# A change to a kernel

A Trainium2 kernel in raw Bass. Each change is traced through the code before it is run; then its result is given, and at the end why.

## The inputs

From the reference program:

~~~python
kernel_name = 'mk_conv_seq_d4_conv_nchw256_r4_f172ab'
~~~

The reference program's inputs, by name, type and shape:

~~~text
x: float32 [8, 64, 16, 16]
L0_conv_Wq: float32 [8, 64]
L0_conv_bq: float32 [8]
L0_conv_Wk: float32 [8, 64]
L0_conv_bk: float32 [8]
L0_conv_Wv: float32 [32, 64]
L0_conv_bv: float32 [32]
L0_conv_Wo: float32 [64, 32]
L0_conv_bo: float32 [64]
L0_conv_gamma: float32 [1]
L1_conv_Wq: float32 [8, 64]
L1_conv_bq: float32 [8]
L1_conv_Wk: float32 [8, 64]
L1_conv_bk: float32 [8]
L1_conv_Wv: float32 [64, 64]
L1_conv_bv: float32 [64]
L2_conv_gamma0: float32 [64]
L2_conv_beta0: float32 [64]
L2_conv_w0: float32 [64, 64, 3, 3]
L2_conv_gamma1: float32 [64]
L2_conv_beta1: float32 [64]
L2_conv_w1: float32 [64, 64, 3, 3]
L3_conv_weight: float32 [4, 4, 16]
L3_conv_bias: float32 [4, 16]
~~~

## The kernel

This version passes the check below. Parts that the changes do not touch are left out, as marked.

~~~python
from contextlib import ExitStack
import concourse.bass as bass
import numpy as np
from concourse import mybir
F32 = mybir.dt.float32
F16 = mybir.dt.float16
BF16 = mybir.dt.bfloat16
U32 = mybir.dt.uint32
ALU = mybir.AluOpType
ACT = mybir.ActivationFunctionType
AX = mybir.AxisListType
P = 128
B, C, H, W = 8, 64, 16, 16
G = 2
PAIRS = B // G
N = H * W
CH = N // P
FREE = PAIRS * N
LAYERS = 2
ITERS = LAYERS * PAIRS
CQ = C // 8
CV = C // 2
PARTS = ((0, 0), (0, 1), (1, 0), (1, 1), (0, 2), (2, 0), (1, 2), (2, 1))
SPLIT = 3
BLOCK = 32
PART_ROWS = (0, 64, 96)
TAPS = 9
HALF = 512
Q = 4
CJ = C // Q
NTOT = B * N
BN_EPS = 1e-5
M2 = 2
WARM = (4, 6, 2, 4, 1, 15)
LEAD = 5
WARM_START = (6, 5, 4)
E_MIN = 3.2e-19
FP16_ROOM = 128.0
(P_BQK0, P_BQK1, P_GAMMA, P_BO, P_BV0, P_BV1, P_BNG0, P_BNB0, P_BNG1, P_BNB1,
 P_BIAS3) = range(11)
P_W3 = 11
P_COLS = P_W3 + Q * Q
K_ID = 0
K_M2 = K_ID + P
K_FIRST = K_M2 + 1
K_AVG = K_FIRST
K_DIF = K_AVG + P
K_REP = K_DIF + P
K_ONES = K_REP + P
K_MASKJ = K_ONES + P
K_HOT = K_MASKJ + C
K_EXPO = K_HOT + Q
K_EPSN = K_EXPO + Q
K_OWN = K_EPSN + Q * Q
K_COLS = K_OWN + G * P
A_P0, A_V0, A_O0, A_P1, A_V1 = (P * n for n in range(5))
A_COLS = 5 * P
def constants():
# ... lines 59 to 74 left out
    for g in range(G):
        k[:, K_OWN + g * P:K_OWN + (g + 1) * P] = same_c * (part[:, None] // C == g)
    return k
def selectors():
    out = np.zeros((P, 3, P), np.float16)
    out[:, 0] = np.eye(P)
    for g in range(G):
        for n, pair in enumerate(PARTS):
            for o in range(2):
                for ch in range(CQ):
                    row = PART_ROWS[pair[o]] + (o * G + g) * CQ + ch
                    out[row, 1 + o, g * C + n * CQ + ch] = 1.0
    return out
def build(nc, x, attn_w, params, consts, select, conv_w, out):
    with ExitStack() as ctx:
        def sb(name, shape, dt=F32):
            return ctx.enter_context(nc.sbuf_tensor(name, shape, dt))
        def sem(name):
            return ctx.enter_context(nc.semaphore(name))
# ... lines 94 to 103 left out
        qk = sb("qk", [P, ITERS, 2, N], BF16)
        vt = sb("vt", [P, 2, CH, P])
        negmax = sb("negmax", [P, 2, G * CH])
        total = sb("total", [P, 2, G * CH])
        lntot = sb("lntot", [P, 2, G * CH])
        shift = sb("shift", [P, 2, CH, P])
        shift_t = sb("shift_t", [P, 2, N], BF16)
        ones16 = sb("ones16", [P, P], BF16)
        probs = sb("probs", [P, 2, G, CH, N])
        stats = [sb(f"stats{n}", [P, 6 * k]) for n, k in ((0, PAIRS), (1, PAIRS))]
        mv = [sb(f"mv{n}", [P, 2]) for n in range(2)]
# ... lines 115 to 150 left out
        hot01 = [sb(f"hot01{n}", [P, Q]) for n in range(2)]
        tt = sb("tt", [P, Q, 2 * Q])
        upd = sb("upd", [P, Q, 2 * Q])
        inv = sb("inv", [P, Q - 1])
        piv = sb("piv", [P, 1])
        prod = sb("prod", [P, Q, Q])
        coef = sb("coef", [P, Q])
        final_w = sb("final_w", [P, Q, CJ])
        res = sb("res", [P, FREE])
        both = ctx.enter_context(nc.psum_tensor("both", [P, 2, HALF], F32))
        banks = [both[:, n - 2] if n in (2, 3) else
                 ctx.enter_context(nc.psum_tensor(f"bank{n}", [P, HALF], F32)) for n in range(8)]
        GROUPS = 6 * PAIRS
        pb_rep, pb_v, pb_pv = banks[0], banks[1], banks[3]
        pb_rows = pb_v[:, N:2 * N]
        pb_s, pb_t = [banks[n] for n in (2, 4, 5)], banks[6:8]
        pb_conv = [[banks[n] for n in ns] for ns in ((0, 1, 4, 5), (6, 7, 2, 0))]
        pb_small = banks[3]
        pb_e = banks[0]
        pb_yt = banks[4:8]
        pb_gram = banks[1]
        pb_out = [[banks[n] for n in ns] for ns in ((6, 7), (4, 5), (2, 0), (6, 7))]
        PIECES = tuple((k, first) for k in (0, 2) for first in (0, P))
        pb_warm = banks[6]
        pb_q = banks[1]
        pb_mean = banks[7]
        R_COL = 64
        pb_taps = banks[7][:, N:N + C]
        pb_pivot = banks[1][:, N:N + 1]
        pb_bias = banks[4]
        pb_means = banks[2]
        x_in = [sem(f"x_in{n}") for n in range(PAIRS)]
        p0_in, vo0_in, aw1_in = sem("p0_in"), sem("vo0_in"), sem("aw1_in")
        prm_in, id_in, half_in, kst_in = sem("prm_in"), sem("id_in"), sem("half_in"), sem("kst_in")
        cw_in = [sem(f"cw_in{n}") for n in range(2)]
        wv0_mm, wv0_set, const0_set = sem("wv0_mm"), sem("wv0_set"), sem("const0_set")
        gbo_set = sem("gbo_set")
        proj_mm, part0_out = sem("proj_mm"), sem("part0_out")
        part1_out, part2_out = sem("part1_out"), sem("part2_out")
        rep_mm, qk_out, k0_out = sem("rep_mm"), sem("qk_out"), sem("k0_out")
        v_mm, v_out = sem("v_mm"), sem("v_out")
        s_mm, max_out = sem("s_mm"), sem("max_out")
        total_out, ln_out, shift_out = sem("total_out"), sem("ln_out"), sem("shift_out")
        shift0_out, shift1_out = sem("shift0_out"), sem("shift1_out")
        rows_mm, rows_out = sem("rows_mm"), sem("rows_out")
        shift_set, ones16_set = sem("shift_set"), sem("ones16_set")
        pow2_out = sem("pow2_out")
# ... lines 198 to 227 left out
        res_act, res_dve = sem("res_act"), sem("res_dve")
        dmean_out = sem("dmean_out")
        hot = kst[:, K_HOT:K_HOT + Q]
        block = ctx.enter_context(nc.Block())
        def x_of(i):
            lay, b = divmod(i, PAIRS)
            return xs[lay][:, b * N:(b + 1) * N]
        def wait_x(eng, i):
            if i < PAIRS:
                eng.wait_ge(x_in[i], 16)
            else:
                eng.wait_ge(x_out, i - PAIRS + 1)
        def mixed(i):
            return pb_pv[:, 0:N] if i < ITERS - 1 else pb_rep[:, 0:N]
        def lanes(g):
            return slice(g * C, (g + 1) * C)
        def quarter(q):
            return slice(q * N, (q + 1) * N)
        def proj(i):
            return {1: banks[7], 3: pb_v}.get(i, pb_pv)[:, N:2 * N]
        def bias_of(i):
            return P_BQK0 if i < PAIRS else P_BQK1
        def tops(t):
            return t.bitcast(BF16)[:, 1::2]
        def shifts_of(i, part):
            return shift[:, i % 2].rearrange("p u (g c) -> p g u c", g=G)[:, :, :, part]
        def shift_tops(i, part):
            view = shift[:, i % 2].bitcast(BF16)
            return view.rearrange("p u (g c) -> p g u c", g=G)[:, :, :, 2 * part + 1]
        def kept(d, size):
            return slice(max(0, -d), size - max(0, d))
        def shifted(d, size):
            return slice(max(0, d), size + min(0, d))
        def result(n, g):
            first = n * N + g * P
            return res[:, first:first + P]
        def img(ap):
            return ap.rearrange("p (r w) -> p r w", r=H)
        @block.sync
        def _(sp):
# ... lines 268 to 284 left out
        def _(pool):
            nc.gpsimd.memset(shift[:], 0.0).then_inc(shift_set, 1)
            nc.gpsimd.memset(ones16[:], 1.0).then_inc(ones16_set, 1)
            def parts1(i):
                pool.wait_ge(part0_out, i + 1)
                pool.wait_ge(part1_out, i)
                some = cut[PART_ROWS[1]:P, i]
                nc.gpsimd.tensor_tensor(some, some, tops(some), ALU.subtract).then_inc(part1_out, 1)
            def parts2(i):
                pool.wait_ge(part1_out, i + 1)
                pool.wait_ge(part2_out, i)
                some = cut[PART_ROWS[2]:P, i]
                nc.gpsimd.tensor_tensor(some, some, tops(some), ALU.subtract).then_inc(part2_out, 1)
            def shifts(i):
                pool.wait_ge(ln_out, i + 1)
                if i == 0:
                    pool.wait_ge(shift_set, 1)
                if i >= 2:
                    pool.wait_ge(rows_mm, i - 1)
                nc.gpsimd.tensor_tensor(shifts_of(i, 0), negmax[:, i % 2].rearrange("p (g u) -> p g u", g=G),
                                        lntot[:, i % 2].rearrange("p (g u) -> p g u", g=G),
# ... lines 306 to 348 left out
            def tap_values(n):
                pool.wait_ge(sign_out, n + 1)
                pool.wait_ge(pow2_out, 1)
                nc.gpsimd.tensor_scalar(taps[n][:], sign[n][:], pow2[:, n:n + 1], 1.0,
                                        ALU.mult, ALU.mult).then_inc(taps_out, 1)
                pool.wait_ge(taps_out, n + 1)
# ... lines 355 to 397 left out
            def power(j):
                nc.gpsimd.tensor_tensor(roots[:, j:j + 1], pivot[:, j:j + 1], kst[:, K_EXPO + j:K_EXPO + j + 1],
                                        ALU.pow).then_inc(root_out, 1)
                pool.wait_ge(root_out, j + 1)
# ... lines 402 to 407 left out
        def _(act):
            act.dma_start(aw[:, A_P0:A_V0], attn_w[:, A_P0:A_V0]).then_inc(p0_in, 16)
            act.dma_start(aw[:, A_V0:A_P1], attn_w[:, A_V0:A_P1]).then_inc(vo0_in, 16)
            nc.scalar.preload_act_table_set("natural_log_exp_and_others")
            act.wait_ge(prm_in, 16)
            def first_bias():
                nc.scalar.activation(gbo[:], prm[:, P_BO:P_BO + 1], ACT.Identity,
                                     scale=prm[:, P_GAMMA:P_GAMMA + 1]).then_inc(gbo_set, 1)
            def value_weights():
                act.wait_ge(wv0_mm, 1)
                nc.scalar.activation(wv0[:], pb_e[:, 0:P], ACT.Identity,
                                     scale=prm[:, P_GAMMA:P_GAMMA + 1]).then_inc(wv0_set, 1)
            def value_bias():
                act.wait_ge(gbo_set, 1)
                nc.scalar.activation(const0[:], pb_e[:, P:P + 1], ACT.Identity, scale=prm[:, P_GAMMA:P_GAMMA + 1],
                                     bias=gbo[:]).then_inc(const0_set, 1)
            def totals(i, g, halves=range(CH)):
                if i >= 2:
                    act.wait_ge(shift_out, i - 1)
                act.wait_ge(max_out, 2 * i + g + 1)
                for t in halves:
                    n = g * CH + t
                    part = pb_s[(2 * i + g) % 3][:, t * N:(t + 1) * N]
                    nc.scalar.activation(part, part, ACT.Exp,
                                         bias=negmax[:, i % 2, n:n + 1],
                                         accum_out=total[:, i % 2, n:n + 1]).then_inc(total_out, 1)
            def logs(i):
                act.wait_ge(total_out, 4 * i + 4)
                nc.scalar.activation(lntot[:, i % 2, :], total[:, i % 2, :], ACT.Ln).then_inc(ln_out, 1)
            def signs(n):
                act.wait_ge(cw_in[n], 16)
                nc.scalar.activation(sign[n][:], cw[n][:], ACT.Sign).then_inc(sign_out, 1)
            def exps(i, images=range(G)):
                if i >= 2:
                    act.wait_ge(pv_mm, i - 1)
                for g in images:
                    act.wait_ge(t_mm, 2 * i + g + 1)
                    nc.scalar.activation(probs[:, i % 2, g], pb_t[g][:].rearrange("p (t n) -> p t n", t=CH),
                                         ACT.Exp).then_inc(exp_out, 1)
            def shift_rows(i):
                act.wait_ge(rows_mm, i + 1)
                if i >= 2:
                    act.wait_ge(t_mm, 2 * (i - 1))
                nc.scalar.activation(shift_t[:, i % 2, :], pb_rows, ACT.Identity).then_inc(rows_out, 1)
            first_bias()
            act.wait_ge(rep_mm, 1)
            nc.scalar.activation(qk[:, 0, 1], pb_s[2][:, 0:N], ACT.Identity).then_inc(k0_out, 1)
            totals(0, 0)
            totals(0, 1)
            logs(0)
            totals(1, 0)
            shift_rows(0)
            totals(1, 1, range(0, 1))
            value_weights()
            totals(1, 1, range(1, 2))
            value_bias()
            logs(1)
            exps(0)
            totals(2, 0)
            totals(2, 1, range(0, 1))
            shift_rows(1)
            totals(2, 1, range(1, 2))
            logs(2)
            exps(1)
            totals(3, 0)
            shift_rows(2)
            totals(3, 1)
            logs(3)
            exps(2)
            shift_rows(3)
            totals(4, 0)
            totals(4, 1, range(0, 1))
            exps(3)
            totals(4, 1, range(1, 2))
            logs(4)
            totals(5, 0)
            totals(5, 1)
            logs(5)
            shift_rows(4)
            exps(4)
            totals(6, 0)
            shift_rows(5)
            totals(6, 1)
            exps(5, range(0, 1))
            logs(6)
            exps(5, range(1, 2))
            totals(7, 0)
            shift_rows(6)
            totals(7, 1)
            logs(7)
            exps(6)
            shift_rows(7)
            exps(7)
            signs(0)
            signs(1)
            act.wait_ge(last_stats, 1)
            nc.scalar.activation(xs[LAYERS][:, quarter(PAIRS - 1)], mixed(ITERS - 1), ACT.Identity).then_inc(x_last, 1)
            act.wait_ge(x_last, 1)
            for n in range(2):
                if n == 1:
                    act.wait_ge(tap_mm, 1)
                    nc.scalar.activation(tap_all[:], pb_taps, ACT.Identity).then_inc(tap_sum_out, 1)
                act.wait_ge(var_out, n + 1)
                nc.scalar.activation(lnvar[n][:], mv[n][:, 1:2], ACT.Ln).then_inc(lnvar_out, 1)
# ... lines 512 to 530 left out
                if n == 0:
                    act.wait_ge(e_mm, 1)
                    nc.scalar.activation(emean[:], pb_mean[:, 0:2], ACT.Identity).then_inc(emean_out, 1)
            act.wait_ge(pivot_mm, 1)
            act.wait_ge(pivot_set, 2)
            nc.scalar.activation(npre[:], pb_pivot, ACT.Identity, scale=nscale[:],
                                 bias=nxm[:]).then_inc(pre_out, 1)
            act.wait_ge(pre_out, 1)
            for q in range(0, PAIRS, 2):
                nc.scalar.activation(xc[:, quarter(q)], xs[LAYERS][:, quarter(q)], ACT.Identity,
                                     bias=npre[:]).then_inc(xc_out, 1)
            for q in range(PAIRS - 1):
                act.wait_ge(yt_mm, q + 1)
                nc.scalar.activation(yt[:, 2 * q:2 * q + 2],
                                     pb_yt[q][:, 0:2 * P].rearrange("p (k g c) -> p k g c", k=2, g=G),
                                     ACT.Identity).then_inc(yt_out, 1)
            act.wait_ge(sum_mm, 1)
            nc.scalar.activation(dmean[:], pb_bias[:, 0:1], ACT.Identity, scale=-2.0 / NTOT).then_inc(dmean_out, 1)
            act.wait_ge(dmean_out, 1)
            for q in range(2):
                nc.scalar.activation(zc[:, quarter(q)], yc[:, quarter(q)], ACT.Identity,
                                     bias=dmean[:]).then_inc(zc_out, 1)
            for n in range(2):
                act.wait_ge(root_out, n + 1)
                if n:
                    act.wait_ge(hot_out, 1)
                nc.scalar.activation(hot01[n][:], hot01[0][:] if n else hot, ACT.Identity,
                                     scale=roots[:, n:n + 1]).then_inc(hot_out, 1)
            act.wait_ge(pivot_out, Q - 1)
# ... lines 560 to 562 left out
            for q in range(2, PAIRS):
                nc.scalar.activation(zc[:, quarter(q)], yc[:, quarter(q)], ACT.Identity,
                                     bias=dmean[:]).then_inc(zc_out, 1)
            for n in range(len(PIECES)):
                act.wait_ge(fin_mm, 2 * n + 1)
                nc.scalar.activation(result(n, 0), pb_out[n][0][:, 0:P], ACT.Identity,
                                     bias=prm[:, P_BIAS3:P_BIAS3 + 1]).then_inc(res_act, 1)
        @block.tensor
        def _(pe):
            mm = nc.tensor.matmul
            ident = kst[:, K_ID:K_ID + P]
            def value_weights():
                pe.wait_ge(vo0_in, 16)
                pe.wait_ge(prm_in, 16)
                pe.wait_ge(qk_out, 3)
                mm(pb_e[:, 0:P], aw[0:C, A_V0:A_V0 + P], aw[0:C, A_O0:A_O0 + P], start=True, stop=True)
                mm(pb_e[:, P:P + 1], aw[0:C, A_O0:A_O0 + P], prm[0:C, P_BV0:P_BV0 + 1],
                   start=True, stop=True).then_inc(wv0_mm, 1)
            one = nc.const_aps.tensor(1.0, (P, 1), BF16)
            filler, filled = one.to_broadcast([P, P]), one.to_broadcast([P, HALF])
            def keep_warm(count, bank=pb_warm):
                for _ in range(count):
                    for h in range(2):
                        mm(bank[lanes(h)], filler[:, lanes(h)], filled, start=True, stop=True)
            def project(i):
                wait_x(pe, i)
                if i in (0, PAIRS):
                    pe.wait_ge(p0_in if i == 0 else aw1_in, 16)
                if i >= 2:
                    pe.wait_ge(part0_out, i - 1 if i < PAIRS else i)
                w = A_P0 if i < PAIRS else A_P1
                for h in range(2):
                    last = mm(proj(i)[lanes(h)], aw[:, w + h * C:w + (h + 1) * C], x_of(i), start=True, stop=True)
                last.then_inc(proj_mm, 1)
            def replicate(i):
                pe.wait_ge(part2_out, i + 1)
                if i == 0:
                    pe.wait_ge(half_in, 16)
                else:
                    pe.wait_ge(qk_out, i)
                    pe.wait_ge(k0_out, 1)
                if i == 3:
                    pe.wait_ge(const0_set, 1)
                for o in range(2):
                    for h in range(2):
                        to = pb_s[2][lanes(h), 0:N] if i == 0 and o == 1 else pb_rep[lanes(h), o * N:(o + 1) * N]
                        last = mm(to, half[:, 1 + o, lanes(h)], tops(cut[:, i]),
                                  start=True, stop=True)
                last.then_inc(rep_mm, 1)
            def values(i, rows_done):
                wait_x(pe, i)
                if i >= 1:
                    pe.wait_ge(v_out, i)
                pe.wait_ge(rows_out, rows_done)
                if i == 0:
                    pe.wait_ge(wv0_set, 1)
                wv = wv0[:] if i < PAIRS else aw[:, A_V1:A_V1 + P]
                for t in range(CH):
                    for h in range(2):
                        cols = t * P + h * C
                        last = mm(pb_v[lanes(h), t * P:(t + 1) * P], x_of(i)[:, cols:cols + C], wv,
                                  start=True, stop=True)
                last.then_inc(v_mm, 1)
            def scores(i):
                pe.wait_ge(qk_out, i + 1)
                if i == 0:
                    pe.wait_ge(k0_out, 1)
                for g in range(G):
                    unit = 2 * i + g
                    if unit >= 3:
                        pe.wait_ge(total_out, CH * (unit - 2))
                for t in range(CH):
                    for g in range(G):
                        rows = slice(C * g, C * (g + 1))
                        last = mm(pb_s[(2 * i + g) % 3][:, t * N:(t + 1) * N], qk[rows, i, 0, t * P:(t + 1) * P],
                                  qk[rows, i, 1, :], start=True, stop=True)
                        if t == CH - 1:
                            last.then_inc(s_mm, 1)
            def scores_t(i):
                if i == 0:
                    pe.wait_ge(part0_out, 2)
                    pe.wait_ge(ones16_set, 1)
                else:
                    pe.wait_ge(exp_out, 2 * i)
                for t in range(CH):
                    for g in range(G):
                        rows = slice(C * g, C * (g + 1))
                        mm(pb_t[g][:, t * N:(t + 1) * N], qk[rows, i, 1, t * P:(t + 1) * P],
                           qk[rows, i, 0, :], start=(t == 0), stop=False, skip_group_check=True)
            def add_shifts(i):
                pe.wait_ge(rows_out, i + 1)
                for g in range(G):
                    rows = slice(C * g, C * (g + 1))
                    mm(pb_t[g][:].rearrange("p (t n) -> p t n", t=CH), ones16[rows, :],
                       shift_t[rows, i % 2, :].unsqueeze(1).to_broadcast([C, CH, N]),
                       start=False, stop=True, skip_group_check=True).then_inc(t_mm, 1)
            def shifts_to_rows(i, values_done):
                pe.wait_ge(shift_out, i + 1)
                if i == 0:
                    pe.wait_ge(part0_out, PAIRS)
                if i >= 1:
                    pe.wait_ge(v_out, values_done)
                    pe.wait_ge(rows_out, i)
                tops = shift[:, i % 2].bitcast(BF16)
                for u in range(CH):
                    for h in range(2):
                        last = mm(pb_rows[lanes(h), u * P:(u + 1) * P], tops[:, u, P * h + 1:P * (h + 1):2],
                                  half[:, 0, :], start=True, stop=True)
                last.then_inc(rows_mm, 1)
            def last_shortcut():
                pe.wait_ge(base_out, 1)
                pe.wait_ge(id_in, 16)
                pe.wait_ge(qk_out, ITERS)
                for h in range(2):
                    mm(mixed(ITERS - 1)[lanes(h)], ident[:, lanes(h)], base[:], start=True, stop=False,
                       skip_group_check=True)
            def mix(i):
                pe.wait_ge(v_out, i + 1)
                if i < ITERS - 1:
                    pe.wait_ge(part0_out, min(max(i + 4, PAIRS), ITERS))
                    if i >= 1:
                        pe.wait_ge(x_out, i)
                for g in range(G):
                    pe.wait_ge(exp_out, 2 * i + g + 1)
                    for t in range(CH):
                        last = mm(mixed(i)[g * C:(g + 1) * C], vt[:, i % 2, t, g * C:(g + 1) * C],
                                  probs[:, i % 2, g, t, :], start=(t == 0 and i < ITERS - 1), stop=(t == CH - 1),
                                  skip_group_check=(i == ITERS - 1))
                last.then_inc(pv_mm, 1)
            keep_warm(WARM_START[0], pb_t[0])
            project(0)
            project(1)
            replicate(0)
            project(2)
            project(3)
            scores(0)
            scores_t(0)
            replicate(1)
            pe.wait_ge(part0_out, 3)
            keep_warm(WARM_START[1], pb_pv)
            scores(1)
            replicate(2)
            keep_warm(WARM_START[2], pb_pv)
            shifts_to_rows(0, 0)
            value_weights()
            scores(2)
            add_shifts(0)
            values(0, 1)
            replicate(3)
            values(1, 1)
            mix(0)
            shifts_to_rows(1, 2)
            scores_t(1)
            scores(3)
            add_shifts(1)
            project(4)
            values(2, 2)
            scores_t(2)
            shifts_to_rows(2, 3)
            mix(1)
            replicate(4)
            add_shifts(2)
            project(5)
            values(3, 3)
            scores(4)
            scores_t(3)
            shifts_to_rows(3, 4)
            mix(2)
            replicate(5)
            add_shifts(3)
            project(6)
            scores(5)
            mix(3)
            values(4, 4)
            replicate(6)
            project(7)
            shifts_to_rows(4, 5)
            scores_t(4)
            scores(6)
            add_shifts(4)
            values(5, 5)
            shifts_to_rows(5, 6)
            replicate(7)
            scores_t(5)
            add_shifts(5)
            scores(7)
            mix(4)
            last_shortcut()
            shifts_to_rows(6, 6)
            scores_t(6)
            add_shifts(6)
            values(6, 7)
            mix(5)
            shifts_to_rows(7, 7)
            scores_t(7)
            add_shifts(7)
            values(7, 8)
            mix(6)
            mix(7)
            def combine(n, some):
                cols = slice(some.start * 6, some.stop * 6)
                for other in range(2):
                    for g in range(G):
                        h = 1 - g if other else g
                        own = K_OWN + g * P + h * C
                        last = mm(both[lanes(h), 1 - other, cols], kst[lanes(g), own:own + C],
                                  stats[n][lanes(g), cols], start=True, stop=True)
                if some.stop == PAIRS:
                    last.then_inc(comb_mm, 1)
            order = [4] + [k for k in range(TAPS) if k != 4]
            def inputs_ready(n, q, part):
                if part == 1:
                    pe.wait_ge(lo_out, n * PAIRS + q + 1)
                elif q < 2:
                    pe.wait_ge(hi_act, 2 * n + q + 1)
                else:
                    pe.wait_ge(hi_dve, 2 * n + q - 1)
            def conv_tap(n, q, part, k):
# ... lines 781 to 784 left out
                for g in range(G):
                    to = 1 - g if q % 2 else g
                    last = mm(img(pb_conv[n][q][lanes(to), 0:N])[:, kept(dy, H), kept(dx, W)],
                              taps[n][lanes(g), tap, :],
                              (hi, lo)[part][n][lanes(g), q, shifted(dy, H), shifted(dx, W)],
                              start=(part == 0 and k == 0), stop=(part == 1 and k == TAPS - 1),
                              skip_group_check=True)
                if part == 1 and k == TAPS - 1:
                    last.then_inc(conv_mm, 1)
            def conv_steps(n, steps):
                runs = [[(q, part, k) for q in range(first, PAIRS, 2) for part in range(2) for k in range(TAPS)]
                        for first in range(2)]
                for at in steps:
                    if at < len(runs[0]):
                        conv_tap(n, *runs[0][at])
                    if at >= LEAD:
                        conv_tap(n, *runs[1][at - LEAD])
            STEPS = 2 * 2 * TAPS + LEAD
            def transposed(q):
                pe.wait_ge(yc_out, q + 1)
                for k in range(2):
                    col = (2 * q + k) * P
                    last = nc.tensor.transpose(pb_yt[q][:, k * P:(k + 1) * P], yc[:, col:col + P], ident)
                last.then_inc(yt_mm, 1)
            def gram(q):
                if q == PAIRS - 1:
                    pe.wait_ge(yt_dve, 1)
                else:
                    pe.wait_ge(yt_out, q + 1)
                for k in range(2 * q, 2 * q + 2):
                    for g in range(G):
                        last = mm(pb_gram[lanes(g), 0:C], yt[:, k, g, 0:C], yt[:, k, g, :],
                                  start=(k == 0), stop=(k == FREE // P - 1), skip_group_check=True)
                if q == PAIRS - 1:
                    last.then_inc(gram_mm, 1)
            pe.wait_ge(kst_in, 16)
            pe.wait_ge(x_out, ITERS - 1)
# ... lines 822 to 826 left out
            for n in range(2):
                last = mm(pb_mean[:, n:n + 1], kst[:, K_ONES:K_ONES + P], wabs[n][:],
                          start=True, stop=True)
            last.then_inc(e_mm, 1)
            keep_warm(WARM[1], pb_q)
            pe.wait_ge(taps_out, 1)
# ... lines 833 to 840 left out
            for k in range(TAPS):
                last = mm(pb_taps, half[:, 0, :], taps[1][:, k, :], start=(k == 0), stop=(k == TAPS - 1))
            last.then_inc(tap_mm, 1)
            keep_warm(WARM[3])
            pe.wait_ge(z_out, 3)
            mm(pb_small[:, R_COL:R_COL + Q * Q], kst[:, K_REP:K_REP + P], kst[:, K_EPSN:K_EPSN + Q * Q],
               start=True, stop=False, skip_group_check=True)
            pivot_at = 2 * TAPS
# ... lines 849 to 851 left out
            for g in range(G):
                last = mm(pb_pivot[lanes(g)], tap_all[lanes(0)], act_sum[lanes(0)], start=True, stop=True)
            last.then_inc(pivot_mm, 1)
            conv_steps(1, range(pivot_at, STEPS))
            for q in range(PAIRS):
# ... lines 857 to 859 left out
            pe.wait_ge(sum_out, 1)
            mm(pb_means[:, 0:Q], kst[:, K_REP:K_REP + P], sum_q[:], start=True, stop=True).then_inc(means_mm, 1)
            mm(pb_bias[:, 0:1], kst[:, K_AVG:K_AVG + P], sum_all[:], start=True, stop=True).then_inc(sum_mm, 1)
            keep_warm(WARM[4])
            pe.wait_ge(cov_out, 1)
            mm(pb_small[:, R_COL:R_COL + Q * Q], kst[:, K_REP:K_REP + P],
               cov_q[:].rearrange("p i r -> p (i r)"), start=False, stop=True,
               skip_group_check=True).then_inc(cov_mm, 1)
# ... lines 868 to 870 left out
            for n, (k, first) in enumerate(PIECES):
# ... lines 872 to 875 left out
                for g in range(G):
                    for half_out in range(2):
                        at = (k + half_out) * N + first
                        last = mm(pb_out[n][g][lanes(half_out), 0:P], weights[lanes(g)],
                                  zc[lanes(g), at:at + P], start=True, stop=True)
                    last.then_inc(fin_mm, 1)
        @block.vector
        def _(dve):
            ve = nc.vector
            steps = [0]
            def step(ins):
                ins.then_inc(dve_step, 1)
                steps[0] += 1
                dve.wait_ge(dve_step, steps[0])
            dve.wait_ge(prm_in, 16)
            def powers_of_two():
                both_gb = prm[:, P_BNG0:P_BNG0 + 4].rearrange("p (n k) -> p n k", n=2)
                step(ve.tensor_reduce(gb_max[:], both_gb, AX.X, ALU.max, apply_absolute_value=True))
                step(ve.tensor_scalar(gb_room[:], gb_max[:], 1e-30, 1.0 / FP16_ROOM, ALU.max, ALU.mult))
                step(ve.tensor_scalar(pow2[:].bitcast(U32), gb_room[:].bitcast(U32), 0x7F800000, None,
                                      ALU.bitwise_and))
                ve.reciprocal(ipow2[:], pow2[:]).then_inc(pow2_out, 1)
                dve.wait_ge(pow2_out, 1)
                step(ve.tensor_tensor(gb[:], both_gb, ipow2[:].unsqueeze(2).to_broadcast([P, 2, 2]), ALU.mult))
            def weight_sum(n):
                dve.wait_ge(cw_in[n], 16)
                ve.tensor_reduce(wabs[n][:], cw[n][:], AX.XY, ALU.add,
                                 apply_absolute_value=True).then_inc(wabs_out, 1)
            def maxima(i, g):
                if i >= 2:
                    dve.wait_ge(shift_out, i - 1)
                dve.wait_ge(s_mm, 2 * i + g + 1)
                ve.tensor_reduce(negmax[:, i % 2, g * CH:(g + 1) * CH],
                                 pb_s[(2 * i + g) % 3][:].rearrange("p (t n) -> p t n", t=CH),
                                 AX.X, ALU.max, negate=True).then_inc(max_out, 1)
            def first_parts(i):
                dve.wait_ge(proj_mm, i + 1)
                bias = bias_of(i)
                ve.tensor_scalar(cut[:, i], proj(i), prm[:, bias:bias + 1], None, ALU.add).then_inc(part0_out, 1)
            def later_parts(i):
                dve.wait_ge(part0_out, i + 1)
                some = cut[PART_ROWS[1]:P, i]
                ve.tensor_tensor(some, some, tops(some), ALU.subtract).then_inc(part1_out, 1)
                dve.wait_ge(part1_out, i + 1)
                some = cut[PART_ROWS[2]:P, i]
                ve.tensor_tensor(some, some, tops(some), ALU.subtract).then_inc(part2_out, 1)
            def queries_keys(i):
                dve.wait_ge(rep_mm, i + 1)
                if i == 0:
                    ve.tensor_copy(qk[:, 0, 0], pb_rep[:, 0:N]).then_inc(qk_out, 1)
                else:
                    ve.tensor_copy(qk[:, i].rearrange("p o n -> p (o n)"), pb_rep[:]).then_inc(qk_out, 1)
            def values_out(i):
                dve.wait_ge(v_mm, i + 1)
                if i >= 2:
                    dve.wait_ge(pv_mm, i - 1)
                ve.tensor_copy(vt[:, i % 2],
                               pb_v[:, 0:CH * P].rearrange("p (t c) -> p t c", t=CH)).then_inc(v_out, 1)
            def add_shortcut(i):
                lay, b = divmod(i, PAIRS)
                dve.wait_ge(pv_mm, i + 1)
                if i == 0:
                    dve.wait_ge(const0_set, 1)
                const = const0[:] if lay == 0 else prm[:, P_BV1:P_BV1 + 1]
                cols = slice(b * N, (b + 1) * N)
                ve.scalar_tensor_tensor(xs[lay + 1][:, cols], mixed(i), const, xs[lay][:, cols],
                                        ALU.add, ALU.add).then_inc(x_out, 1)
            def statistics(b):
                dve.wait_ge(x_out, ITERS - PAIRS + b + 1)
                some = stats[0][:, 6 * b:6 * b + 6]
                ve.bn_stats(some, xs[LAYERS][:, b * N:(b + 1) * N]).then_inc(stats0_out if b else stats0_raw, 1)
                if b == 0:
                    dve.wait_ge(stats0_raw, 1)
                    ve.tensor_scalar(some[:, M2:M2 + 1], some[:, M2:M2 + 1], BN_EPS * PAIRS * N, None,
                                     ALU.add).then_inc(stats0_out, 1)
            powers_of_two()
            first_parts(0)
            later_parts(0)
            first_parts(1)
            queries_keys(0)
            first_parts(2)
            maxima(0, 0)
            maxima(0, 1)
            queries_keys(1)
            first_parts(3)
            maxima(1, 0)
            queries_keys(2)
            maxima(1, 1)
            maxima(2, 0)
            maxima(2, 1)
            values_out(0)
            queries_keys(3)
            values_out(1)
            add_shortcut(0)
            maxima(3, 0)
            first_parts(4)
            values_out(2)
            maxima(3, 1)
            add_shortcut(1)
            queries_keys(4)
            first_parts(5)
            values_out(3)
            maxima(4, 0)
            maxima(4, 1)
            add_shortcut(2)
            queries_keys(5)
            first_parts(6)
            maxima(5, 0)
            maxima(5, 1)
            add_shortcut(3)
            values_out(4)
            queries_keys(6)
            first_parts(7)
            weight_sum(0)
            maxima(6, 0)
            values_out(5)
            maxima(6, 1)
            queries_keys(7)
            maxima(7, 0)
            maxima(7, 1)
            add_shortcut(4)
            statistics(0)
            values_out(6)
            add_shortcut(5)
            statistics(1)
            weight_sum(1)
            ve.tensor_copy(tt[:, :, Q:2 * Q],
                           prm[:, P_W3:P_W3 + Q * Q].rearrange("p (i r) -> p i r", i=Q)).then_inc(w3_set, 1)
            values_out(7)
            add_shortcut(6)
            statistics(2)
            dve.wait_ge(pv_mm, ITERS)
# ... lines 1008 to 1010 left out
            def flat(t, n, q):
                return t[n][:, q].rearrange("p r w -> p (r w)")
            def first_line(n, q):
                ve.tensor_scalar(act32[:, quarter(q)], zn[n][:, q], rstd[n][:], gb[:, n, 1:2],
                                 ALU.mult, ALU.add).then_inc(line_out, 1)
            def first_low(n, q):
                dve.wait_ge(line_out, 2 * n + q + 1)
                dve.wait_ge(hi_act, 2 * n + q + 1)
                ve.scalar_tensor_tensor(flat(lo, n, q), act32[:, quarter(q)], 0.0, flat(hi, n, q),
                                        ALU.max, ALU.subtract).then_inc(lo_out, 1)
            def later_inputs(n, q):
                dve.wait_ge(act_out, 2 * n + q - 1)
                ve.tensor_copy(flat(hi, n, q), act32[:, quarter(q)]).then_inc(hi_dve, 1)
                dve.wait_ge(hi_dve, 2 * n + q - 1)
                ve.tensor_tensor(flat(lo, n, q), act32[:, quarter(q)], flat(hi, n, q),
                                 ALU.subtract).then_inc(lo_out, 1)
            def conv0_statistics(q):
                dve.wait_ge(conv_mm, q + 1)
                ve.bn_stats(stats[1][:, 6 * q:6 * q + 6], pb_conv[0][q][:, 0:N]).then_inc(stats_out, 1)
# ... lines 1030 to 1082 left out
            def products(j):
                left, cols = Q - 1 - j, 2 * Q - 1 - j
                row = tt[:, j:j + 1, j + 1:].to_broadcast([P, left, cols])
                lij = tt[:, j, j + 1:Q].unsqueeze(2).to_broadcast([P, left, cols])
                return tt[:, j + 1:, j + 1:], upd[:, j + 1:, j + 1:], row, lij
            below, some, row, lij = products(0)
            step(ve.tensor_tensor(some, row, lij, ALU.mult))
# ... lines 1090 to 1114 left out
def kernel(**inputs):
# ... lines 1116 to 1118 left out
    def halves(m):
        return np.concatenate([m, m], axis=0)
    def diagonal(m, rows=C):
        out = np.zeros((P, P), m.dtype)
        out[0:m.shape[0], 0:m.shape[1]] = m
        out[rows:rows + m.shape[0], C:C + m.shape[1]] = m
        return out
    x = a["x"].reshape(G, PAIRS, C, N).transpose(0, 2, 1, 3).reshape(P, FREE)
    def projection(wq, wk):
        out = np.zeros((P, P // BLOCK, 2, G, CQ), wq.dtype)
        for g in range(G):
            rows = slice(g * C, (g + 1) * C)
            out[rows, :, 0, g] = wq.T[:, None, :]
            out[rows, :, 1, g] = wk.T[:, None, :]
        return out.reshape(P, P)
    attn_w = np.concatenate([
        projection(a["L0_conv_Wq"], a["L0_conv_Wk"]),
# ... lines 1136 to 1140 left out
        both = np.concatenate([a[f"L{lay}_conv_b{o}"] for o in "qqkk"])
# ... lines 1142 to 1158 left out
    t = {name: nc.dram_tensor(name, v.shape, mybir.dt.from_np(v.dtype), kind="ExternalInput").ap()
         for name, v in arrays.items()}
    out = nc.dram_tensor("out", (P, FREE), F32, kind="ExternalOutput").ap()
# ... lines 1162 to 1166 left out
    tiles = got.reshape(2, C, PAIRS // 2, G, N).transpose(3, 2, 0, 1, 4)
    return tiles.reshape(B, C, H, W)
~~~

## The check

Each version is built for the chip and then run in the instruction-level simulator with its race detector on. The run must end, and the outputs must be finite and agree with the reference within bounds. A version can fail by a data race, a semaphore race, a deadlock, NaN or inf, wrong values, a read of memory that it has not written, or a refusal by the build. The simulator fills memory that was never written with NaN and refuses most reads of bytes that still belong to an earlier tile.

## Change 1, to the kernel above

~~~diff
--- before.py
+++ after.py
@@ -162,11 +162,10 @@
                  ctx.enter_context(nc.psum_tensor(f"bank{n}", [P, HALF], F32)) for n in range(8)]
         GROUPS = 6 * PAIRS
         pb_rep, pb_v, pb_pv = banks[0], banks[1], banks[3]
-        pb_rows = pb_v[:, N:2 * N]
         pb_s, pb_t = [banks[n] for n in (2, 4, 5)], banks[6:8]
         pb_conv = [[banks[n] for n in ns] for ns in ((0, 1, 4, 5), (6, 7, 2, 0))]
         pb_small = banks[3]
-        pb_e = banks[0]
+        pb_e = banks[6]
         pb_yt = banks[4:8]
         pb_gram = banks[1]
         pb_out = [[banks[n] for n in ns] for ns in ((6, 7), (4, 5), (2, 0), (6, 7))]
@@ -239,6 +238,8 @@
                 eng.wait_ge(x_out, i - PAIRS + 1)
         def mixed(i):
             return pb_pv[:, 0:N] if i < ITERS - 1 else pb_rep[:, 0:N]
+        def rows_of(i):
+            return pb_s[(2 * i + 1) % 3][:, 0:N]
         def lanes(g):
             return slice(g * C, (g + 1) * C)
         def quarter(q):
@@ -421,6 +422,10 @@
                 act.wait_ge(gbo_set, 1)
                 nc.scalar.activation(const0[:], pb_e[:, P:P + 1], ACT.Identity, scale=prm[:, P_GAMMA:P_GAMMA + 1],
                                      bias=gbo[:]).then_inc(const0_set, 1)
+            def first_values():
+                act.wait_ge(v_mm, 1)
+                nc.scalar.activation(vt[:, 0], pb_v[:, 0:CH * P].rearrange("p (t c) -> p t c", t=CH),
+                                     ACT.Identity).then_inc(v_out, 1)
             def totals(i, g, halves=range(CH)):
                 if i >= 2:
                     act.wait_ge(shift_out, i - 1)
@@ -448,25 +453,23 @@
                 act.wait_ge(rows_mm, i + 1)
                 if i >= 2:
                     act.wait_ge(t_mm, 2 * (i - 1))
-                nc.scalar.activation(shift_t[:, i % 2, :], pb_rows, ACT.Identity).then_inc(rows_out, 1)
+                nc.scalar.activation(shift_t[:, i % 2, :], rows_of(i), ACT.Identity).then_inc(rows_out, 1)
             first_bias()
+            value_weights()
+            value_bias()
             act.wait_ge(rep_mm, 1)
             nc.scalar.activation(qk[:, 0, 1], pb_s[2][:, 0:N], ACT.Identity).then_inc(k0_out, 1)
             totals(0, 0)
             totals(0, 1)
             logs(0)
+            first_values()
             totals(1, 0)
-            shift_rows(0)
-            totals(1, 1, range(0, 1))
-            value_weights()
-            totals(1, 1, range(1, 2))
-            value_bias()
+            totals(1, 1)
             logs(1)
             exps(0)
             totals(2, 0)
-            totals(2, 1, range(0, 1))
             shift_rows(1)
-            totals(2, 1, range(1, 2))
+            totals(2, 1)
             logs(2)
             exps(1)
             totals(3, 0)
@@ -574,7 +577,6 @@
             def value_weights():
                 pe.wait_ge(vo0_in, 16)
                 pe.wait_ge(prm_in, 16)
-                pe.wait_ge(qk_out, 3)
                 mm(pb_e[:, 0:P], aw[0:C, A_V0:A_V0 + P], aw[0:C, A_O0:A_O0 + P], start=True, stop=True)
                 mm(pb_e[:, P:P + 1], aw[0:C, A_O0:A_O0 + P], prm[0:C, P_BV0:P_BV0 + 1],
                    start=True, stop=True).then_inc(wv0_mm, 1)
@@ -601,19 +603,16 @@
                 else:
                     pe.wait_ge(qk_out, i)
                     pe.wait_ge(k0_out, 1)
-                if i == 3:
-                    pe.wait_ge(const0_set, 1)
                 for o in range(2):
                     for h in range(2):
                         to = pb_s[2][lanes(h), 0:N] if i == 0 and o == 1 else pb_rep[lanes(h), o * N:(o + 1) * N]
                         last = mm(to, half[:, 1 + o, lanes(h)], tops(cut[:, i]),
                                   start=True, stop=True)
                 last.then_inc(rep_mm, 1)
-            def values(i, rows_done):
+            def values(i):
                 wait_x(pe, i)
                 if i >= 1:
                     pe.wait_ge(v_out, i)
-                pe.wait_ge(rows_out, rows_done)
                 if i == 0:
                     pe.wait_ge(wv0_set, 1)
                 wv = wv0[:] if i < PAIRS else aw[:, A_V1:A_V1 + P]
@@ -627,6 +626,8 @@
                 pe.wait_ge(qk_out, i + 1)
                 if i == 0:
                     pe.wait_ge(k0_out, 1)
+                if i >= 2:
+                    pe.wait_ge(rows_out, i - 1)
                 for g in range(G):
                     unit = 2 * i + g
                     if unit >= 3:
@@ -642,6 +643,7 @@
                 if i == 0:
                     pe.wait_ge(part0_out, 2)
                     pe.wait_ge(ones16_set, 1)
+                    pe.wait_ge(const0_set, 1)
                 else:
                     pe.wait_ge(exp_out, 2 * i)
                 for t in range(CH):
@@ -656,17 +658,12 @@
                     mm(pb_t[g][:].rearrange("p (t n) -> p t n", t=CH), ones16[rows, :],
                        shift_t[rows, i % 2, :].unsqueeze(1).to_broadcast([C, CH, N]),
                        start=False, stop=True, skip_group_check=True).then_inc(t_mm, 1)
-            def shifts_to_rows(i, values_done):
+            def shifts_to_rows(i):
                 pe.wait_ge(shift_out, i + 1)
-                if i == 0:
-                    pe.wait_ge(part0_out, PAIRS)
-                if i >= 1:
-                    pe.wait_ge(v_out, values_done)
-                    pe.wait_ge(rows_out, i)
                 tops = shift[:, i % 2].bitcast(BF16)
                 for u in range(CH):
                     for h in range(2):
-                        last = mm(pb_rows[lanes(h), u * P:(u + 1) * P], tops[:, u, P * h + 1:P * (h + 1):2],
+                        last = mm(rows_of(i)[lanes(h), u * P:(u + 1) * P], tops[:, u, P * h + 1:P * (h + 1):2],
                                   half[:, 0, :], start=True, stop=True)
                 last.then_inc(rows_mm, 1)
             def last_shortcut():
@@ -691,72 +688,71 @@
                 last.then_inc(pv_mm, 1)
             keep_warm(WARM_START[0], pb_t[0])
             project(0)
+            value_weights()
             project(1)
             replicate(0)
             project(2)
-            project(3)
             scores(0)
             scores_t(0)
+            project(3)
             replicate(1)
-            pe.wait_ge(part0_out, 3)
+            values(0)
             keep_warm(WARM_START[1], pb_pv)
             scores(1)
             replicate(2)
             keep_warm(WARM_START[2], pb_pv)
-            shifts_to_rows(0, 0)
-            value_weights()
+            shifts_to_rows(0)
+            add_shifts(0)
             scores(2)
-            add_shifts(0)
-            values(0, 1)
             replicate(3)
-            values(1, 1)
+            values(1)
+            shifts_to_rows(1)
             mix(0)
-            shifts_to_rows(1, 2)
             scores_t(1)
             scores(3)
             add_shifts(1)
             project(4)
-            values(2, 2)
+            values(2)
             scores_t(2)
-            shifts_to_rows(2, 3)
+            shifts_to_rows(2)
             mix(1)
             replicate(4)
             add_shifts(2)
             project(5)
-            values(3, 3)
+            values(3)
             scores(4)
             scores_t(3)
-            shifts_to_rows(3, 4)
+            shifts_to_rows(3)
             mix(2)
             replicate(5)
             add_shifts(3)
             project(6)
             scores(5)
             mix(3)
-            values(4, 4)
+            values(4)
             replicate(6)
             project(7)
-            shifts_to_rows(4, 5)
+            shifts_to_rows(4)
             scores_t(4)
             scores(6)
             add_shifts(4)
-            values(5, 5)
-            shifts_to_rows(5, 6)
+            values(5)
+            shifts_to_rows(5)
             replicate(7)
             scores_t(5)
             add_shifts(5)
             scores(7)
             mix(4)
             last_shortcut()
-            shifts_to_rows(6, 6)
+            shifts_to_rows(6)
             scores_t(6)
             add_shifts(6)
-            values(6, 7)
+            values(6)
             mix(5)
-            shifts_to_rows(7, 7)
+            shifts_to_rows(7)
             scores_t(7)
             add_shifts(7)
-            values(7, 8)
+            values(7)
             mix(6)
             mix(7)
             def combine(n, some):
@@ -910,6 +906,8 @@
                                  AX.X, ALU.max, negate=True).then_inc(max_out, 1)
             def first_parts(i):
                 dve.wait_ge(proj_mm, i + 1)
+                if i == 3:
+                    dve.wait_ge(v_mm, 1)
                 bias = bias_of(i)
                 ve.tensor_scalar(cut[:, i], proj(i), prm[:, bias:bias + 1], None, ALU.add).then_inc(part0_out, 1)
             def later_parts(i):
@@ -931,6 +929,9 @@
                     dve.wait_ge(pv_mm, i - 1)
                 ve.tensor_copy(vt[:, i % 2],
                                pb_v[:, 0:CH * P].rearrange("p (t c) -> p t c", t=CH)).then_inc(v_out, 1)
+            def first_shift_rows():
+                dve.wait_ge(rows_mm, 1)
+                ve.tensor_copy(shift_t[:, 0, :], rows_of(0)).then_inc(rows_out, 1)
             def add_shortcut(i):
                 lay, b = divmod(i, PAIRS)
                 dve.wait_ge(pv_mm, i + 1)
@@ -959,14 +960,14 @@
             queries_keys(1)
             first_parts(3)
             maxima(1, 0)
+            maxima(1, 1)
+            first_shift_rows()
             queries_keys(2)
-            maxima(1, 1)
             maxima(2, 0)
             maxima(2, 1)
-            values_out(0)
             queries_keys(3)
+            add_shortcut(0)
             values_out(1)
-            add_shortcut(0)
             maxima(3, 0)
             first_parts(4)
             values_out(2)
~~~

### Trace

1. The hunks in order.
 - `pb_rows` goes, and `pb_e` moves from bank 0 to bank 6.
 - `rows_of(i)` is added: columns 0:N of the score bank of unit 2i+1.
 - ScalarE gains `first_values`, which reads bank 1, writes `vt[:, 0]` and increments `v_out`. Its `value_weights` and `value_bias` move to the front, and `shift_rows(0)` goes.
 - TensorE `value_weights` loses the wait `qk_out` 3. `replicate(3)` loses `const0_set`. `values` loses its `rows_out` wait.
 - `scores(i>=2)` gains `rows_out >= i-1`. `scores_t(0)` gains `const0_set`. `shifts_to_rows` loses its `part0_out`, `v_out` and `rows_out` waits.
 - The TensorE order changes: `project(3)` moves after `scores_t(0)`, `pe.wait_ge(part0_out, 3)` is dropped, and `values(0)` stands before the first `keep_warm(..., pb_pv)`.
 - VectorE: `first_parts(3)` gains `v_mm` 1, `first_shift_rows` is added, `values_out(0)` goes, and `add_shortcut(0)` precedes `values_out(1)`.

2. `pb_e` in bank 6. Does anything else touch bank 6 early? `keep_warm(WARM_START[0], pb_t[0])` and `project(0)` precede it on the same queue, where matmuls complete in program order. ScalarE waits `wv0_mm` 1 before reading. The next writer is `scores_t(0)`, which now waits `const0_set` 1, the increment after the last read of `pb_e`. The dropped `qk_out` 3 and `replicate(3)` waits protected bank 0 only. Closed by `pe.wait_ge(const0_set, 1)`.

3. `rows_of` banks. Units 1, 3, 5, 7, 9, 11, 13, 15 modulo 3 give 1, 0, 2, 1, 0, 2, 1, 0, hence banks 4, 2, 5, 4, 2, 5, 4, 2. Is unit 2i+1 finished when rows(i) is written? `shifts_to_rows` waits `shift_out >= i+1`; by `ln_out` i+1 and `total_out` 4i+4 the exponentials and, before them, the maxima of that unit are done. The following tenant is unit 2i+4, in `scores(i+2)`.
 - i=0: `shifts_to_rows(0)` is issued before `scores(2)`, which waits `rows_out` 1.
 - i=3: before `scores(5)`, which waits `rows_out` 4.
 - i=5: before `scores(7)`, which waits `rows_out` 6.
 - i=6 and 7 have no successor unit, and `add_shifts(6)` and `add_shifts(7)` wait `rows_out` 7 and 8 before TensorE goes on to convolution or `combine`.
 These hold by the waits named.

4. Mixed producers of one semaphore. `rows_out` gets its first increment from VectorE and later ones from ScalarE. Can the ScalarE increment come first? `shift_rows(1)` waits `rows_mm` 2, and TensorE reaches `shifts_to_rows(1)` only after `add_shifts(0)` waited `rows_out` 1, so no. `v_out` gets its first increment from ScalarE; `values_out(1)` on VectorE waits `v_mm` 2, and `values(1)` waits `v_out` 1 first. Both are ordered.

5. Deadlock check. `first_shift_rows` waits `rows_mm` 1; TensorE reaches it after `replicate(2)`, which needs `qk_out` 2 and `part2_out` 3, both independent of that VectorE step. `scores(1)` needs `qk_out` 2 and totals of unit 0. `first_parts(3)` waits `v_mm` 1, and `values(0)` needs only `wv0_set` and `x_in[0]`. `add_shortcut(0)` before `values_out(1)` needs `mix(0)`, which needs `v_out` 1, `part0_out` 4 and `exp_out`, all supplied earlier; `values(2)`, needing `v_out` 2, follows `project(4)`, needing `x_out` 1. In the middle, `scores(6)` needs `rows_out` 5 from `shift_rows(4)`, which follows `totals(5, 1)` and stands before `totals(6, 0)`. No cycle appears.

6. Operands and buffers. `first_shift_rows` copies fp32 PSUM to BF16 SBUF on VectorE, and `first_values` copies PSUM to `vt` on ScalarE; both directions are allowed. `vt[:, 0]` is next written by `values_out(2)` after `pv_mm` 1. `shift_t[:, 0]` is next written by `shift_rows(2)` after `t_mm` 2. Closed.

7. The dropped `pe.wait_ge(part0_out, 3)`. `project(2)` writes `proj(2)`, which is `pb_pv[:, N:2*N]`, bank 3. VectorE reads it in `first_parts(2)` with `ve.tensor_scalar(cut[:, i], proj(i), ...)`, whose increment makes `part0_out` 3. `keep_warm(WARM_START[1], pb_pv)` runs five double passes writing `bank[lanes(h)]` over all 512 columns, so it overwrites columns 256:512 of bank 3. Does another wait on the TensorE queue, between `project(2)` and this `keep_warm`, imply `part0_out` 3?
 - `scores(0)`: `qk_out` 1, `k0_out` 1. `queries_keys(0)` stands before `first_parts(2)` on VectorE, so it proves nothing.
 - `scores_t(0)`: `part0_out` 2, `ones16_set`, `const0_set`.
 - `project(3)`: `part0_out >= i - 1` = 2.
 - `replicate(1)`: `part2_out` 2, fed by `parts2(1)` from `part1_out` 2 from `part0_out` 2; also `qk_out` 1 and `k0_out` 1.
 - `values(0)`: `x_in[0]` and `wv0_set`.
 None reaches 3. The first wait that would is `replicate(2)` with `part2_out` 3, after this `keep_warm`; it does cover the second one, `WARM_START[2]`. The new `v_mm` wait in `first_parts(3)` points from TensorE to VectorE, so it does not hold the filler back.

8. The consequence: a TensorE write and a VectorE read of the same bytes of bank 3 with no order between them. If the filler lands first, `cut[:, 2]` takes filler sums. The Trainium skill's PSUM page also names a TensorE write and a VectorE read in one bank and quadrant at once as a collision the hardware does not arbitrate.

9. Bank 1, the second place. `first_parts(3)` reads `pb_v[:, N:2*N]` after `v_mm` 1, and `first_values` on ScalarE reads `pb_v[:, 0:N]` after the same `v_mm` 1. Is one ordered after the other? `first_values` follows `logs(0)`, which depends on totals of unit 1; `first_parts(3)` follows `queries_keys(1)`. Neither waits on the other. The same PSUM page counts ScalarE reads against VectorE reads in one bank as collisions, so this is a further possible conflict, though the bytes differ. `values(1)` itself is safe: `replicate(3)` before it needs `part2_out` 4, hence `part0_out` 4.

10. Weighing. Banks for rows, the shared semaphores and progress all hold. The missing edge between `first_parts(2)` and the first `keep_warm` on `pb_pv` is met earliest and exists whatever the schedule; in time the read probably comes first, which leaves some chance if only actual overlap were judged. The bank 1 reads add a second unordered pair. The forecast is that the race detector reports an unordered PSUM access.

Verdict before the run: it fails with a data race (chance of passing: 14 in 100).

### Result

The version failed with a data race.

~~~text
PsumBankConflict: PSUM bank conflict (core 0): PE WRITE(both) and the earlier DVE READ(both) both use PSUM bank 1, partitions 0-31, and nothing orders them: the earlier instruction is DVE instruction #11 and engine PE is only synchronized with DVE instructions through #10.
Prior Instruction I-1369 : DVE TensorScalarPtr wait:S[proj_mm]>=3 out=[dt.float32@cut_set+512:[[2048, 128], [1, 256]]] in=[dt.float32@both_set+768:[[1024, 128], [1, 256]], dt.float32@prm_set:[[27, 128], [1, 1]]] op0=AluOpType.add reverse0=False op1=AluOpType.bypass reverse1=False apply_transpose=False is_tensor_scalar_addr=False is_scalar_tensor_tensor=False is_tensor_tensor_scan=False negate_second_output=False  update:S[part0_out]++1
Current Instruction I-539 :  PE Matmult out=[dt.float32@both_set+512:[[1024, 64], [1, 512]]] in=[dt.bfloat16@const-bfloat16-1.0_set:[[1, 128], [0, 512]], dt.bfloat16@const-bfloat16-1.0_set:[[1, 128], [0, 64]]] start_tensor_calc=True stop_tensor_calc=True tile_size=(128, 64) tile_position=(0, 0) 
~~~

## Trying a fix

Steps 7 and 8 found it: DVE I-1369 is `first_parts(2)` reading `both` from +768, PE I-539 the `WARM_START[1]` filler; `part0_out` 3 must return before the filler. Step 9's unordered pair on `banks[1]` is mended too: `first_values` waits for `first_parts(3)`, `part0_out` 4.

~~~diff
--- before.py
+++ after.py
@@ -425,4 +425,5 @@
             def first_values():
                 act.wait_ge(v_mm, 1)
+                act.wait_ge(part0_out, PAIRS)
                 nc.scalar.activation(vt[:, 0], pb_v[:, 0:CH * P].rearrange("p (t c) -> p t c", t=CH),
                                      ACT.Identity).then_inc(v_out, 1)
@@ -698,4 +699,5 @@
             replicate(1)
             values(0)
+            pe.wait_ge(part0_out, 3)
             keep_warm(WARM_START[1], pb_pv)
             scores(1)
~~~

The filler now follows the read in `first_parts(2)`, and the ScalarE read of `banks[1]` follows the VectorE read. Neither wait closes a cycle: `first_parts(2)` needs `proj_mm` 3, and `first_parts(3)` needs `v_mm` 1 and `rep_mm` 2, none of which depends on `first_values`. The other bank moves recount as ordered. The remaining risk is a hidden conflict involving lines left out, such as the Pool order, which seems small. Chance of passing: 88 in 100.

The patched version passed the check.

The patched version was not run on a chip. Restoring the wait cures the reported fault but gives up the overlap of the filler with `first_parts(2)`. The wait in `first_values` gives up the overlap with `first_parts(3)`; no run tested it alone, so it is not shown that the check asks for it. By the PSUM page, a ScalarE read and a VectorE read of one bank and quadrant at once do collide, so the order has a reason on a chip. Waiting for `v_out` 1 in `first_parts(3)` would be the other place for that order.

## Why change 1 failed

The rule comes from the message: two engines that use one PSUM bank and the same partitions need an order. The message's bank 1 is the second half of `both` (+512 and +768), which the code calls `banks[3]`; it is not the code's `banks[1]` of step 9. The Trainium skill's PSUM page agrees. In the starting kernel, `pe.wait_ge(part0_out, 3)` supplied it.

A chip could be harmed: by that page, overlapping accesses raise `PSUM_COLLISION` and spoil reads, and a filler landing first would put filler sums into `cut[:, 2]`. Whether the two overlap in time on a chip was not tested.

The trace in hindsight. The forecast before the first run was right. Step 7 decided it, naming the dropped wait, the reader and the first filler on `pb_pv`.

One detail there is false: "The first wait that would is `replicate(2)` with `part2_out` 3". `scores(1)` comes earlier and waits `qk_out` 2, raised by `queries_keys(1)`, which follows `first_parts(2)` on VectorE.

Step 9's bank 1 pair was not reported in the failing run. The patched version orders it, so the passing run does not show whether the check would have refused it. Step 10's "the read probably comes first" was a guess about timing; the message calls the read the earlier instruction and shows that order was missing.

To carry over. When instructions are reordered or a wait before an access to a PSUM bank is dropped, list the waits still passed before that access. Check that every earlier read or write of the same bank and partitions by another engine is ordered before it, directly or through a chain of waits. A filler matmul counts as a write like any other.
